# Transformer block: cross-attention, self-attention and gated experts over 32 sequences

A Trainium2 kernel in raw Bass, and a series of changes to it. Each change is traced through the code, then its result is given.

The kernel runs three stages over 1024 tokens: cross-attention to a 257-row context, self-attention, and nine gated experts. Each stage gives every engine its own instruction stream, and counted semaphores order the streams. Cross-attention walks 16 pairs of sequences: the sync queue loads context into two halves of `raw`, the scalar and vector engines split it into `c_hi` and `c_lo`, and the tensor engine forms keys, values, scores and weighted sums in PSUM. Self-attention is a pipeline over eight 128-token tiles, in which step `it` works on tiles `it` to `it - 3` and shares the PSUM buffers `pw` and `pt` among them. The experts stage works on two halves of the tokens and stores each finished tile from one of two halves of `y`.

## The inputs

The reference program's inputs, by name, type and shape:

~~~text
x: float32 [32, 32, 512]
ctx_1024: float32 [32, 257, 512]
mask_1x1xSxS2_ff0: float32 [1, 1, 32, 257]
L0_xattn_Wq: float32 [512, 512]
L0_xattn_bq: float32 [512]
L0_xattn_Wk: float32 [512, 512]
L0_xattn_bk: float32 [512]
L0_xattn_Wv: float32 [512, 512]
L0_xattn_bv: float32 [512]
L0_xattn_Wo: float32 [512, 512]
L0_xattn_bo: float32 [512]
L0_attn_Wqkv: float32 [1536, 512]
L0_attn_bqkv: float32 [1536]
L0_attn_Wproj: float32 [512, 512]
L0_attn_bproj: float32 [512]
L0_attn_qn_w: float32 [32]
L0_attn_kn_w: float32 [32]
L0_ffn_mix_kernel: float32 [3, 512]
L0_ffn_W1: float32 [9, 512, 128]
L0_ffn_b1: float32 [9, 128]
L0_ffn_W2: float32 [9, 128, 512]
L0_ffn_b2: float32 [9, 512]
L0_ffn_Wo1: float32 [512, 128]
L0_ffn_bo1: float32 [128]
L0_ffn_Wo2: float32 [128, 9]
L0_ffn_bo2: float32 [9]
L0_ffn_gamma: float32 [512]
L0_ffn_beta: float32 [512]
~~~

## The kernel

This version passes the check below. Parts that the changes do not touch are left out, as marked.

~~~python
import numpy as np
import concourse.bass as bass
from concourse import mybir
from contextlib import ExitStack
F32 = mybir.dt.float32
F32R = mybir.dt.float32r
I32 = mybir.dt.int32
ALU = mybir.AluOpType
ACT = mybir.ActivationFunctionType
AX = mybir.AxisListType
P = 128
D = 512
H, HD = 16, 32
B, S = 32, 32
T = B * S
NT = T // P
CT = D // P
SK = 257
SM = 256
NPAIR = B // 2
E = 9
DM = P
SCALE = 1.0 / float(np.sqrt(HD))
LN_EPS = 1e-5
RMS_EPS = 1e-6
BIG = 3.0e38
def need(eng, sem, value):
    if isinstance(value, (int, np.integer)) and value <= 0:
        return
    eng.wait_ge(sem, value)
class Chain:
    def __init__(self, eng, sem, start=0):
        self.eng, self.sem, self.start, self.k = eng, sem, start, 0
# ... lines 34 to 44 left out
def build(nc, io, out):
    ctx = ExitStack()
    with ctx:
        def sb(name, shape, dt=F32, c=ctx):
            return c.enter_context(nc.sbuf_tensor(name, shape, dt))
        def sem(name, c=ctx):
            return c.enter_context(nc.semaphore(name))
# ... lines 52 to 55 left out
        O_T = sb("O_T", [P, CT, T])
# ... lines 57 to 59 left out
        experts(nc, io, out, x_nat, ident, ln3, O_T, raw)
def three(eng, out, a_hi, a_lo, b_hi, b_lo, first, last):
    eng.matmul(out, a_hi, b_hi, start=first, stop=False)
    eng.matmul(out, a_lo, b_hi, start=False, stop=False)
    return eng.matmul(out, a_hi, b_lo, start=False, stop=last)
def cross_attention(nc, io, x_nat, ident, O_T, raw, w_in):
    with ExitStack() as ctx:
        def sb(name, shape, dt=F32):
            return ctx.enter_context(nc.sbuf_tensor(name, shape, dt))
        def ps(name, shape):
            return ctx.enter_context(nc.psum_tensor(name, shape, F32))
        def sem(name):
            return ctx.enter_context(nc.semaphore(name))
# ... lines 73 to 76 left out
        KW = SM + 2
# ... lines 78 to 82 left out
        V = sb("V", [P, 4, D])
        masked = sb("masked", [P, 2, CT, SK])
        probs = sb("probs", [P, 2, CT, SK])
        P_T = sb("P_T", [P, 2, 2, D])
        Qd_hi = [sb(f"Qd_hi{j}", [P, CT, P], F32R) for j in range(2)]
        Qd_lo = [sb(f"Qd_lo{j}", [P, CT, P], F32R) for j in range(2)]
        Q_T = sb("Q_T", [P, CT, T])
        mask = sb("mask", [P, SK])
        bq, bk = sb("bq", [P, CT]), sb("bk", [P, CT])
        tail = sb("tail", [P, CT, B])
# ... lines 93 to 97 left out
        same_head = sb("same_head", [P, P])
        same_q = sb("same_q", [P, S])
        q_b_hi, q_b_lo = sb("q_b_hi", [P, CT, S], F32R), sb("q_b_lo", [P, CT, S])
        stats, mv = sb("stats", [P, NT, 6]), sb("mv", [P, NT, 2])
        var, rstd, tmp8 = sb("var", [P, NT]), sb("rstd", [P, NT]), sb("tmp8", [P, NT])
        z = sb("z", [P, 2, D])
        nmax, psum_, rinv = sb("nmax", [P, 2, CT]), sb("psum_", [P, 2, CT]), sb("rinv", [P, 2, CT])
        dtail = sb("dtail", [P, CT, S])
        otail = sb("otail", [P, 2, CT, S])
        pj = [ps(f"pj{i}", [P, D]) for i in range(2)]
        sc = [ps(f"sc{i}", [P, D]) for i in range(2)]
        tp = ps("tp", [P, 2, D])
        po = ps("po", [P, D])
        pb = ps("pb", [P, D])
        x_in, wq_in, wv_in, wk_in, small_in = (sem(n) for n in ("x_in", "wq_in", "wv_in", "wk_in", "small_in"))
        ctx_in = [sem(f"ctx_in{i}") for i in range(2)]
        const_made, z_made, zT_done, zT_hi, zT_lo = (sem(n) for n in ("const_made", "z_made", "zT_done", "zT_hi", "zT_lo"))
        w_hi, w_lo, q_done, q_out = (sem(n) for n in ("w_hi", "w_lo", "q_done", "q_out"))
        tail_done, tail_out, tailT_done, tailT_out = (sem(n) for n in ("tail_done", "tail_out", "tailT_done", "tailT_out"))
        bias_made, dve_step = sem("bias_made"), sem("dve_step")
        ctx_hi, ctx_lo, kv_done, k_hi, k_lo, v_out = (sem(n) for n in ("ctx_hi", "ctx_lo", "kv_done", "k_hi", "k_lo", "v_out"))
        k_tail, q_hi, q_lo, qd_made = (sem(n) for n in ("k_tail", "q_hi", "q_lo", "qd_made"))
        ident_made, heads_made = sem("ident_made"), sem("heads_made")
        s_done, masked_made, exp_done, rinv_made, probs_made = (sem(n) for n in ("s_done", "masked_made", "exp_done", "rinv_made", "probs_made"))
        dt_made, pb_done, ot_made, tr_done, pt_act, pt_dve, pv_done, o_out = (
            sem(n) for n in ("dt_made", "pb_done", "ot_made", "tr_done", "pt_act", "pt_dve", "pv_done", "o_out"))
        s_seen, q_hi_seen = sem("s_seen"), sem("q_hi_seen")
        block = ctx.enter_context(nc.Block())
        @block.sync
        def _(eng):
            eng.dma_start(x_nat[:, :, :], io["x"]).then_inc(x_in, 16)
            eng.dma_start(raw[:, 0, :], io["wq"]).then_inc(wq_in, 16)
            eng.dma_start(bq[:, :], io["bq"]).then_inc(small_in, 16)
            eng.dma_start(bk[:, :], io["bk"]).then_inc(small_in, 16)
            eng.dma_start(tail[:, :, :], io["tail"]).then_inc(small_in, 16)
            for h in range(4):
                eng.dma_start(mask[h * S:(h + 1) * S, :], io["mask"]).then_inc(small_in, 16)
            eng.dma_start(raw[:, 1, :], io["wk"]).then_inc(wk_in, 16)
            eng.wait_ge(w_lo, 1)
            eng.dma_start(raw[:, 0, :], io["wv"]).then_inc(wv_in, 16)
            eng.wait_ge(w_lo, 2)
            eng.dma_start(raw[:, 1, :], io["ctx"][1]).then_inc(ctx_in[1], 16)
            eng.wait_ge(w_lo, 3)
            eng.dma_start(raw[:, 0, :], io["ctx"][0]).then_inc(ctx_in[0], 16)
            with eng.Fori(1, NT) as i:
                for p in range(2):
                    n = 2 * i + p
                    eng.wait_ge(ctx_lo, n - 1)
                    eng.dma_start(raw[:, p, :], io["ctx"][n]).then_inc(ctx_in[p], 16)
            for p in range(2):
                eng.wait_ge(ctx_lo, NPAIR - 1 + p)
                eng.dma_start(raw[:, p, :], io["w5"][p]).then_inc(w_in[p], 16)
        @block.gpsimd
        def _(eng):
            eng.memset(ident[:, :], 0.0).then_inc(const_made, 1)
            eng.wait_ge(const_made, 1)
            eng.affine_select(out=ident[:, :], in_=ident[:, :], compare_op=ALU.not_equal, fill=1.0,
                              base=0, pattern=[[-1, P]], channel_multiplier=1).then_inc(ident_made, 1)
            eng.wait_ge(heads_made, 9)
            eng.wait_ge(q_out, 8)
            def q_blocks(n, j):
                b = 2 * n + j
                cols = bass.ds(b * S, S)
                need(eng, qd_made, 2 * b)
                eng.tensor_copy(q_b_hi[:, :, :], Q_T[:, :, cols]).then_inc(q_hi, 1)
                eng.wait_ge(q_hi, b + 1)
                eng.sem_inc(q_hi_seen, 1)
                eng.tensor_tensor(q_b_lo[:, :, :], Q_T[:, :, cols], q_b_hi[:, :, :].bitcast(F32), ALU.subtract).then_inc(q_lo, 1)
                need(eng, s_done, 4 * (b - 1))
                eng.wait_ge(q_lo, b + 1)
                for Qd, q in ((Qd_hi, q_b_hi[:, :, :].bitcast(F32)), (Qd_lo, q_b_lo)):
                    eng.tensor_tensor(Qd[j][:, :, :].rearrange("p g (h s) -> p g h s", h=4),
                                      q[:, :, :].unsqueeze(2).broadcast_to([P, CT, 4, S]),
                                      same_head[:, :].rearrange("p (h s) -> p h s", h=4).unsqueeze(1).broadcast_to([P, CT, 4, S]),
                                      ALU.mult).then_inc(qd_made, 1)
            def pair(n):
                need(eng, s_done, 8 * n)
                if isinstance(n, int) and n == 0:
                    eng.wait_ge(tailT_out, 5)
                for j in range(2):
                    for K, kt in ((K_hi, kt_hi), (K_lo, kt_lo)):
                        eng.tensor_copy(K[:, :, j, SM:KW],
                                        kt[:, :, bass.ds(2 * n + j, 1)].broadcast_to([P, CT, 2])).then_inc(k_tail, 1)
                q_blocks(n, 0)
                q_blocks(n, 1)
            pair(0)
            pair(1)
            with eng.Fori(1, NT) as i:
                pair(2 * i)
                pair(2 * i + 1)
        @block.tensor
        def _(eng):
# ... lines 190 to 228 left out
            def k_tile(n, p, g):
                if g == 0:
                    eng.wait_ge(ctx_lo, n + 1)
                if g < 2:
                    need(eng, v_out, 4 * n - 1 + g)
                    if isinstance(n, int) and n == 0:
                        eng.wait_ge(q_out, 7 + g)
                else:
                    eng.wait_ge(k_lo, 4 * n + g - 1)
                for c in range(CT):
                    mm = three(eng, pj[g % 2][:, :], wk_hi[:, c, g * P:(g + 1) * P], wk_lo[:, c, g * P:(g + 1) * P],
                               c_hi[p][:, c, :], c_lo[p][:, c, :], c == 0, c == CT - 1)
                mm.then_inc(kv_done, 1)
            def v_tile(n, p, t):
                if t < 2:
                    eng.wait_ge(k_lo, 4 * n + 3 + t)
                else:
                    eng.wait_ge(v_out, 4 * n + t - 1)
                for c in range(CT):
                    mm = three(eng, pj[t % 2][:, :], c_hi[p][:, c, t * P:(t + 1) * P], c_lo[p][:, c, t * P:(t + 1) * P],
                               wv_hi[:, c, :], wv_lo[:, c, :], c == 0, c == CT - 1)
                mm.then_inc(kv_done, 1)
            def scores(n, j):
                eng.wait_ge(k_lo, 4 * n + 4)
                eng.wait_ge(k_tail, 4 * n + 2 * j + 2)
                eng.wait_ge(qd_made, 2 * (2 * n + j + 1))
                for g in range(CT):
                    need(eng, masked_made, 8 * n + 4 * j + g - 1)
                    three(eng, sc[g % 2][:, 0:KW], Qd_hi[j][:, g, :], Qd_lo[j][:, g, :],
                          K_hi[:, g, j, :], K_lo[:, g, j, :], True, True).then_inc(s_done, 1)
            def transposes(n, j):
                b = 2 * n + j
                eng.wait_ge(probs_made, 4 * (b + 1))
                need(eng, pt_act, b)
                need(eng, pt_dve, b)
                for k in range(2):
                    for g in range(CT):
                        mm = eng.transpose(tp[:, k, g * P:(g + 1) * P], probs[:, j, g, k * P:(k + 1) * P], ident[:, :])
                mm.then_inc(tr_done, 1)
                eng.wait_ge(dt_made, b + 1)
                need(eng, ot_made, b)
                eng.matmul(pb[:, 0:P], same_head[:, :], dtail[:, :, :].rearrange("p g s -> p (g s)"),
                           start=True, stop=True).then_inc(pb_done, 1)
            def weighted_sum(n, j):
                b = 2 * n + j
                eng.wait_ge(pt_act, b + 1)
                eng.wait_ge(pt_dve, b + 1)
                eng.wait_ge(v_out, 4 * (n + 1))
                need(eng, o_out, 4 * b)
# ... lines 278 to 309 left out
        def _(eng):
# ... lines 311 to 316 left out
            def z_hi(t):
                eng.wait_ge(zT_done, t + 1)
                split_hi(c_hi[t // 4][:, :, t % 4 * P:(t % 4 + 1) * P],
                         tp[:, t % 2, :].rearrange("p (c n) -> p c n", c=CT)).then_inc(zT_hi, 1)
            def q_evac(k):
                eng.wait_ge(q_done, k + 1)
# ... lines 323 to 338 left out
            for i in range(2):
                eng.wait_ge(tail_done, i + 1)
                eng.activation(tail_nat[:, i, :], sc[i][0:B, :], ACT.Copy).then_inc(tail_out, 1)
            eng.wait_ge(tailT_out, 1)
            split_hi(kt_hi[:, :, :], kt32[:, :, :]).then_inc(tailT_out, 1)
            def ctx_split(n, p, i):
                eng.wait_ge(ctx_in[p], 16 * (i + 1))
                need(eng, kv_done, 8 * (n - 1))
                if isinstance(n, int) and n < 2:
                    eng.wait_ge(q_done, 4 * (n + 1))
                split_hi(c_hi[p][:, :, :], raw[:, p, :].rearrange("p (c n) -> p c n", c=CT)).then_inc(ctx_hi, 1)
            def k_evac(n, g):
                eng.wait_ge(kv_done, 8 * n + g + 1)
                if g == 0:
                    need(eng, s_done, 8 * n)
                eng.activation(K_hi[:, g, :, 0:SM], pj[g % 2][:, :].rearrange("p (j n) -> p j n", j=2),
                               ACT.Identity, bias=bk[:, g:g + 1]).then_inc(k_hi, 1)
            def v_evac(n, t):
                eng.wait_ge(kv_done, 8 * n + 5 + t)
                if t == 0:
                    need(eng, pv_done, 2 * n)
                eng.activation(V[:, t, :], pj[t % 2][:, :], ACT.Copy).then_inc(v_out, 1)
            def exps(n, j):
                b = 2 * n + j
                need(eng, tr_done, b - 1)
                need(eng, dt_made, b - 1)
                for g in range(CT):
                    eng.wait_ge(masked_made, 4 * b + g + 1)
                    eng.activation(probs[:, j, g, :], masked[:, j, g, :], ACT.Exp, bias=nmax[:, j, g:g + 1],
                                   scale=-1.0, accum_out=psum_[:, j, g:g + 1]).then_inc(exp_done, 1)
            def pt_evac(n, j):
                b = 2 * n + j
                eng.wait_ge(tr_done, b + 1)
                need(eng, pv_done, b - 1)
                eng.activation(P_T[:, j, 0, :], tp[:, 0, :], ACT.Copy).then_inc(pt_act, 1)
            def pair(n, p, i, first, last):
                k_evac(n, 0)
                if not first:
                    pt_evac(n - 1, 1)
                for g in range(1, CT):
                    k_evac(n, g)
                v_evac(n, 0)
                exps(n, 0)
                v_evac(n, 1)
                if not last:
                    ctx_split(n + 1, 1 - p, i + p)
                exps(n, 1)
                v_evac(n, 2)
                pt_evac(n, 0)
                v_evac(n, 3)
            ctx_split(0, 0, 0)
            pair(0, 0, 0, True, False)
            pair(1, 1, 0, False, False)
            with eng.Fori(1, NT - 1) as i:
                pair(2 * i, 0, i, False, False)
                pair(2 * i + 1, 1, i, False, False)
            pair(NPAIR - 2, 0, NT - 1, False, False)
            pair(NPAIR - 1, 1, NT - 1, False, True)
            pt_evac(NPAIR - 1, 1)
        @block.vector
        def _(eng):
# ... lines 400 to 452 left out
            eng.tensor_copy(vt[:, :, :], tails_T[:, 1]).then_inc(tailT_out, 1)
            def ctx_split(n, p):
                eng.wait_ge(ctx_hi, n + 1)
                split_lo(c_lo[p][:, :, :], raw[:, p, :].rearrange("p (c n) -> p c n", c=CT), c_hi[p][:, :, :]).then_inc(ctx_lo, 1)
            def k_evac(n, g):
                eng.wait_ge(k_hi, 4 * n + g + 1)
                eng.scalar_tensor_tensor(out=K_lo[:, g, :, 0:SM], in0=pj[g % 2][:, :].rearrange("p (j n) -> p j n", j=2),
                                         scalar=bk[:, g:g + 1], in1=K_hi[:, g, :, 0:SM].bitcast(F32),
                                         op0=ALU.add, op1=ALU.subtract).then_inc(k_lo, 1)
            def mask_max(n, j):
                b = 2 * n + j
                need(eng, exp_done, 4 * (b - 1))
                for g in range(CT):
                    eng.wait_ge(s_done, 4 * b + g + 1)
                    eng.sem_inc(s_seen, 1)
                    eng.tensor_tensor_reduce(masked[:, j, g, :], sc[g % 2][:, 0:SK], mask[:, :], -1.0, BIG,
                                             ALU.add, ALU.min, nmax[:, j, g:g + 1]).then_inc(masked_made, 1)
            def normalise(n, j):
                b = 2 * n + j
                eng.wait_ge(exp_done, 4 * (b + 1))
                eng.reciprocal(rinv[:, j, :], psum_[:, j, :]).then_inc(rinv_made, 1)
                eng.wait_ge(rinv_made, b + 1)
                for g in range(CT):
                    eng.tensor_scalar(probs[:, j, g, :], probs[:, j, g, :], rinv[:, j, g:g + 1], None,
                                      ALU.mult).then_inc(probs_made, 1)
                eng.wait_ge(probs_made, 4 * (b + 1))
                need(eng, pb_done, b)
                eng.tensor_tensor(dtail[:, :, :], same_q[:, :].unsqueeze(1).broadcast_to([P, CT, S]),
                                  probs[:, j, :, SM:SK].broadcast_to([P, CT, S]), ALU.mult).then_inc(dt_made, 1)
            def pt_evac(n, j):
                b = 2 * n + j
                eng.wait_ge(tr_done, b + 1)
                need(eng, pv_done, b - 1)
                eng.tensor_copy(P_T[:, j, 1, :], tp[:, 1, :]).then_inc(pt_dve, 1)
                eng.wait_ge(pb_done, b + 1)
                need(eng, o_out, 4 * (b - 1))
                eng.tensor_tensor(otail[:, j, :, :], pb[:, 0:P].rearrange("p (g s) -> p g s", g=CT),
                                  vt[:, :, bass.ds(b, 1)].broadcast_to([P, CT, S]), ALU.mult).then_inc(ot_made, 1)
            def o_evac(n, j):
                b = 2 * n + j
                eng.wait_ge(pv_done, b + 1)
                eng.wait_ge(ot_made, b + 1)
                for h in range(4):
                    r = slice(h * S, (h + 1) * S)
                    eng.tensor_tensor(O_T[r, :, bass.ds(b * S, S)], po[r, :].rearrange("p (g n) -> p g n", g=CT)[:, :, r],
                                      otail[r, j, :, :], ALU.add).then_inc(o_out, 1)
            def pair(n, p, first, last):
                k_evac(n, 0)
                if not first:
                    pt_evac(n - 1, 1)
                k_evac(n, 1)
                if not first:
                    o_evac(n - 1, 0)
                k_evac(n, 2)
                if not first:
                    o_evac(n - 1, 1)
                k_evac(n, 3)
                mask_max(n, 0)
                if not last:
                    ctx_split(n + 1, 1 - p)
                mask_max(n, 1)
                normalise(n, 0)
                pt_evac(n, 0)
                normalise(n, 1)
            ctx_split(0, 0)
            pair(0, 0, True, False)
            pair(1, 1, False, False)
            with eng.Fori(1, NT - 1) as i:
                pair(2 * i, 0, False, False)
                pair(2 * i + 1, 1, False, False)
            pair(NPAIR - 2, 0, False, False)
            pair(NPAIR - 1, 1, False, True)
# ... lines 525 to 535 left out
def row_on_all(v):
    return v.unsqueeze(0).broadcast_to([P, v.shape[0]])
def self_attention(nc, io, x_nat, ident, O_T, raw, w_in, ln3):
    with ExitStack() as ctx:
        def sb(name, shape, dt=F32):
            return ctx.enter_context(nc.sbuf_tensor(name, shape, dt))
        def ps(name, shape):
            return ctx.enter_context(nc.psum_tensor(name, shape, F32))
        def sem(name):
            return ctx.enter_context(nc.semaphore(name))
# ... lines 546 to 584 left out
        def has(it, lag):
            return not isinstance(it, int) or 0 <= it - lag < NT
        block = ctx.enter_context(nc.Block())
        @block.sync
        def _(eng):
            for name, dst in (("bv", bv[:, :]), ("bo", bo[:, :]), ("bqkv", bqkv[:, :, :].rearrange("p a n -> p (a n)")),
                              ("bproj", bproj[:, :]), ("qn", qk_w[:, 0, :]), ("kn", qk_w[:, 1, :])):
                eng.dma_start(dst, io[name] if name == "bv" else row_on_all(io[name])).then_inc(small_in, 16)
            for i in range(2, 5):
                eng.wait_ge(wlo, i - 1)
                eng.dma_start(raw[:, i % 2, :], io["w5"][i]).then_inc(w_in[i % 2], 16)
        @block.gpsimd
        def _(eng):
            eng.wait_ge(small_in, 6 * 16)
            def body(it):
                if has(it, 0):
                    cols = bass.ds(it * P, P)
                    need(eng, olo_made, it)
                    eng.tensor_tensor(o_b[:, :, :], O_T[:, :, cols], bv[:, :].unsqueeze(2).broadcast_to([P, CT, P]),
                                      ALU.add).then_inc(ob_made, 1)
                    eng.wait_ge(ob_made, it + 1)
                    need(eng, wo_done, it)
                    eng.sem_inc(pool_seen, 1)
                    eng.tensor_copy(o_hi[:, :, :], o_b[:, :, :]).then_inc(ohi_made, 1)
                    eng.wait_ge(ohi_made, it + 1)
                    eng.tensor_tensor(o_lo[:, :, :], o_b[:, :, :], o_hi[:, :, :].bitcast(F32), ALU.subtract).then_inc(olo_made, 1)
                if has(it, 1):
                    u = it - 1
                    eng.wait_ge(qkn_made, u + 1)
                    eng.tensor_tensor(qk[:, :, :].rearrange("p i (h d) -> p i h d", h=H),
                                      qk[:, :, :].rearrange("p i (h d) -> p i h d", h=H),
                                      qk_w[:, :, :].unsqueeze(2).broadcast_to([P, 2, H, HD]), ALU.mult).then_inc(qkw_made, 1)
                if has(it, 0):
                    eng.wait_ge(z2_made, it + 1)
                    eng.sem_inc(pool_seen, 1)
                    eng.tensor_tensor(x_nat[:, bass.ds(it, 1), :], x_nat[:, bass.ds(it, 1), :], bproj[:, :].unsqueeze(1),
                                      ALU.add).then_inc(x1b_made, 1)
            steps(eng, body)
        @block.tensor
        def _(eng):
            def project(out, hi, lo, i):
                for c in range(CT):
                    mm = three(eng, out, hi[:, c, :], lo[:, c, :], w_hi[i][:, c, :], w_lo[i][:, c, :], c == 0, c == CT - 1)
                return mm
            def body(it):
                if has(it, 2):
                    u = it - 2
                    eng.wait_ge(qkw_made, u + 1)
                    need(eng, z2lo_made, u + 2 if has(it, 1) else u + 1)
                    for i in range(2):
                        if i == 1:
                            need(eng, z3T_out, u - 1)
                        for g in range(CT):
                            mm = eng.transpose(pt[i][:, g * P:(g + 1) * P], qk[:, i, g * P:(g + 1) * P], ident[:, :])
                        mm.then_inc(qkT_done, 1)
                if has(it, 3):
                    u = it - 3
                    eng.wait_ge(o2lo_made, u + 1)
                    if isinstance(it, int) and it == 3:
                        eng.wait_ge(wlo, 5)
                    if has(it, 2):
                        eng.wait_ge(qk_out, 2 * (u + 2))
                    else:
                        eng.wait_ge(x2_made, u)
                    project(pw[0][:, :], o2_hi, o2_lo, 4).then_inc(proj_done, 1)
                if has(it, 0):
                    if isinstance(it, int):
                        eng.wait_ge(wlo, 1 + 4 * (it == 2))
                    eng.wait_ge(olo_made, it + 1)
                    need(eng, x2_made, it - 2)
                    if has(it, 2):
                        eng.wait_ge(qk_out, 2 * (it - 1))
                    else:
                        need(eng, x1_made, it)
                    project(pw[0][:, :], o_hi, o_lo, 0).then_inc(wo_done, 1)
                if has(it, 2):
                    u = it - 2
                    eng.wait_ge(qT_out, u + 1)
                    eng.wait_ge(kT_out, u + 1)
                    need(eng, o2lo_made, u)
                    eng.sem_inc(pe_seen, 1)
                    for g in range(CT):
                        for b in range(4):
                            for r in range(4):
                                rows, cols = slice(r * HD, (r + 1) * HD), slice(b * S, (b + 1) * S)
                                mm = eng.matmul(pa[cols, r, g * S:(g + 1) * S], q_T[rows, g, cols], k_T[rows, g, cols],
                                                start=True, stop=True)
                    mm.then_inc(s_done, 1)
                if has(it, 1):
                    u = it - 1
                    eng.wait_ge(z2lo_made, u + 1)
                    for i in range(3):
                        if isinstance(it, int) and it == 1:
                            eng.wait_ge(wlo, i + 2)
                        if i == 0:
                            need(eng, v_out, u)
                        elif i == 1:
                            if has(it, 0):
                                eng.wait_ge(x1_made, it + 1)
                            else:
                                eng.wait_ge(x2_made, it - 2)
                        else:
                            eng.wait_ge(qk_out, 2 * u + 1)
# ... lines 688 to 700 left out
                if has(it, 0):
                    eng.wait_ge(z2_made, it + 1)
                    need(eng, qT_out, it - 1)
                    if not has(it, 2):
                        need(eng, z2lo_made, it)
                    for c in range(CT):
                        mm = eng.transpose(pt[0][:, c * P:(c + 1) * P], z2[:, c * P:(c + 1) * P], ident[:, :])
                    mm.then_inc(z2T_done, 1)
                if has(it, 3):
                    u = it - 3
                    eng.wait_ge(z3_made, u + 1)
                    if has(it, 2):
                        eng.wait_ge(kT_out, u + 2)
                    else:
                        eng.wait_ge(z3T_out, u)
                    for c in range(CT):
                        mm = eng.transpose(pt[1][:, c * P:(c + 1) * P], z3s[:, c * P:(c + 1) * P], ident[:, :])
                    mm.then_inc(z3T_done, 1)
            steps(eng, body)
        @block.scalar
        def _(eng):
            for i in range(5):
                eng.wait_ge(w_in[i % 2], 16 * (i // 2 + 1))
                eng.activation(w_hi[i][:, :, :], raw[:, i % 2, :].rearrange("p (c n) -> p c n", c=CT), ACT.Copy).then_inc(whi, 1)
            def body(it):
                if has(it, 2):
                    u = it - 2
                    eng.wait_ge(qkT_done, 2 * u + 1)
                    need(eng, s_done, u)
                    eng.activation(q_T[:, :, :].rearrange("p g t -> p (g t)"), pt[0][:, :], ACT.Copy).then_inc(qT_out, 1)
                    eng.wait_ge(qkT_done, 2 * u + 2)
                    eng.activation(k_T[:, :, :].rearrange("p g t -> p (g t)"), pt[1][:, :], ACT.Copy).then_inc(kT_out, 1)
                    eng.wait_ge(shifted, u + 1)
                    eng.activation(e[:, :], e[:, :], ACT.Exp).then_inc(e_made, 1)
                if has(it, 1):
                    u = it - 1
                    eng.wait_ge(qk_out, 2 * u + 2)
                    eng.activation(sq[:, :], qk[:, :, :].rearrange("p i n -> p (i n)"), ACT.Square).then_inc(sq_made, 1)
                if has(it, 2):
                    u = it - 2
                    eng.wait_ge(pv_done, u + 1)
                    need(eng, proj_done, u)
                    eng.activation(o2_hi[:, :, :].rearrange("p g (b s) -> p b g s", b=4),
                                   pa[:, :, 0:P].rearrange("p b (g s) -> p b g s", g=CT), ACT.Copy).then_inc(o2hi_made, 1)
                if has(it, 0):
                    eng.wait_ge(z2T_done, it + 1)
                    need(eng, qkv_done, 3 * it)
                    eng.activation(z2_hi[:, :, :].rearrange("p c t -> p (c t)"), pt[0][:, :], ACT.Copy).then_inc(z2hi_made, 1)
                if has(it, 3):
                    u = it - 3
                    eng.wait_ge(z3T_done, u + 1)
                    eng.activation(O_T[:, :, bass.ds(u * P, P)], pt[1][:, :].rearrange("p (c t) -> p c t", c=CT),
                                   ACT.Copy).then_inc(z3T_out, 1)
            steps(eng, body)
        @block.vector
        def _(eng):
# ... lines 757 to 763 left out
            def body(it):
                whole = not isinstance(it, int)
                ch = Chain(eng, step, count["at"] if not whole else count["at"] + (it - 3) * PER_STEP)
                if has(it, 3):
# ... lines 768 to 771 left out
                    ins = eng.tensor_tensor(x_u, pw[0][:, :].unsqueeze(1), x_u, ALU.add)
                    ins.then_inc(x2_made, 1)
                    eng.wait_ge(x2_made, u + 1)
                    need(eng, z3T_done, u)
                    layer_norm(eng, ch, stats, mv, rstd, tmp, x_u, z3s[:, :].unsqueeze(1),
# ... lines 777 to 780 left out
                if has(it, 0):
                    x_t = x_nat[:, bass.ds(it, 1), :]
                    ch.link(eng.tensor_tensor(x_t, x_t, bo[:, :].unsqueeze(1), ALU.add))
                    eng.wait_ge(wo_done, it + 1)
                    eng.tensor_tensor(x_t, pw[0][:, :].unsqueeze(1), x_t, ALU.add).then_inc(x1_made, 1)
                    eng.wait_ge(x1_made, it + 1)
                    need(eng, z2T_done, it)
                    layer_norm(eng, ch, stats, mv, rstd, tmp, x_t, z2[:, :].unsqueeze(1),
# ... lines 789 to 841 left out
            RSQRT = 2 + 3 * 4
            PER_STEP = (3 + RSQRT + 2) + (1 + 3 + RSQRT) + 1 + 3 + (2 + RSQRT)
            steps(eng, body)
def experts(nc, io, out, x_nat, ident, ln3, z_T, raw):
    HT = T // 2
    NH = NT // 2
    EC = 3
    with ExitStack() as ctx:
        def sb(name, shape, dt=F32):
            return ctx.enter_context(nc.sbuf_tensor(name, shape, dt))
        def ps(name, shape):
            return ctx.enter_context(nc.psum_tensor(name, shape, F32))
        def sem(name):
            return ctx.enter_context(nc.semaphore(name))
        BF = mybir.dt.bfloat16
# ... lines 857 to 870 left out
        rank = sb("rank", [P, E])
        gs, key, top = sb("gs", [P, NH, E]), sb("key", [P, NH, E]), sb("top", [P, NH])
        choice = sb("choice", [P, NH, E])
        choice_T, choice_b = sb("choice_T", [E, HT], F32R), sb("choice_b", [E, HT], BF)
        sel = sb("sel", [E, E, P], BF)
        chosen = sb("chosen", [P, 2, HT], BF)
        h = xm[:, 0:2, :]
        z = sb("z3n", [P, 2, D])
        h_hi, h_lo = sb("h_hi", [P, E, HT], F32R), sb("h_lo", [P, E, HT], F32R)
        stats, mv, rstd, tmp = sb("stats3", [P, 6]), sb("mv3", [P, 2]), sb("rstd3", [P, 1]), sb("tmp3", [P, 1])
        ph = [ps(f"ph{i}", [P, D]) for i in range(2)]
        pc = [ps(f"pc{i}", [P, D]) for i in range(2)]
        pg = ps("pg", [P, D])
        py = [ps(f"py{i}", [P, D]) for i in range(2)]
        small_in, w1_in, w2_in = sem("small_in3"), sem("w1_in"), sem("w2_in")
        (whi, wlo, mix_made, xmhi, xmlo, g_done, th_made, gs_done, choice_made, cT_done, cT_out, cb_out, consts, pc_done,
         pc_out, h_done, h_made, hhi, hlo, y_done, y_made, xb_made, zn_made, fin, step) = (
            sem("s3_" + n) for n in (
                "whi wlo mix_made xmhi xmlo g_done th_made gs_done choice_made cT_done cT_out cb_out consts pc_done "
                "pc_out h_done h_made hhi hlo y_done y_made xb_made zn_made fin step").split())
        dve_seen = sem("dve_seen3")
        stored = [sem(f"stored{p}") for p in range(2)]
        block = ctx.enter_context(nc.Block())
        def landing(i):
            return raw[:, i % 2, 0:CT * EC * DM]
        @block.sync
        def _(eng):
            eng.dma_start(y[:, 0, :], io["wo1"]).then_inc(small_in, 16)
            for name, dst in (("mixw", mixw[:, :, :].rearrange("p a c -> p (a c)")), ("wo2", wo2[:, :]), ("b1", b1[:, :]),
                              ("bo1", bo1[:, :]), ("b2", b2)):
                eng.dma_start(dst, io[name]).then_inc(small_in, 16)
            for name, dst in (("bo2", bo2[:, :]), ("gamma", gamma[:, :]), ("beta", beta[:, :])):
                eng.dma_start(dst, row_on_all(io[name])).then_inc(small_in, 16)
            for i in range(3):
                need(eng, wlo, i - 1 + 1 if i >= 2 else 0)
                eng.dma_start(landing(i), io["w1"][i]).then_inc(w1_in, 16)
                eng.wait_ge(w1_in, 16 * (i + 1))
            for i in range(3):
                eng.wait_ge(wlo, i + 3)
                eng.dma_start(landing(i + 3), io["w2"][i]).then_inc(w2_in, 16)
                eng.wait_ge(w2_in, 16 * (i + 1))
            for t in range(NT):
                eng.wait_ge(fin, t + 1)
                eng.dma_start(out[t], y[:, t % 2, :]).then_inc(stored[t % 2], 16)
            for p in range(2):
                eng.wait_ge(stored[p], 16 * NH)
        @block.gpsimd
        def _(eng):
            eng.wait_ge(small_in, 9 * 16)
            for t in range(NT):
                need(eng, y_made, t - 1)
                eng.tensor_scalar(z[:, t % 2, :], x_nat[:, t, :], ln3[:, t, 0:1], ln3[:, t, 1:2],
                                  ALU.subtract, ALU.mult).then_inc(zn_made, 1)
                eng.wait_ge(zn_made, t + 1)
                eng.tensor_tensor(x_nat[:, t, :], x_nat[:, t, :], beta[:, :], ALU.add).then_inc(xb_made, 1)
        @block.tensor
        def _(eng):
            for hf in range(2):
                eng.wait_ge(wlo, 1)
                eng.wait_ge(xmlo, hf + 1)
                for c in range(CT):
                    mm = three(eng, pg[:, :], g_hi[:, c, :], g_lo[:, c, :], xm_hi[:, c, :], xm_lo[:, c, :], c == 0, c == CT - 1)
                mm.then_inc(g_done, 1)
                def hidden(e):
                    k = E * hf + e
                    if hf == 0 and e % EC == 0:
                        eng.wait_ge(wlo, 2 + e // EC)
                    need(eng, h_made, k - 1)
                    for c in range(CT):
                        cols = slice(e % EC * DM, (e % EC + 1) * DM)
                        mm = three(eng, ph[k % 2][:, :], w1_hi[:, e // EC, c, cols], w1_lo[:, e // EC, c, cols],
                                   xm_hi[:, c, :], xm_lo[:, c, :], c == 0, c == CT - 1)
                    mm.then_inc(h_done, 1)
                def spread(e):
                    k = E * hf + e
# ... lines 946 to 963 left out
                for t in range(NH):
# ... lines 965 to 970 left out
                    for e in range(E):
                        if t == 0:
                            eng.wait_ge(hlo, E * hf + e + 1)
                            if hf == 0 and e % EC == 0:
                                eng.wait_ge(wlo, 5 + e // EC)
                        mm = three(eng, py[k % 2][:, :], h_hi[:, e, cols], h_lo[:, e, cols], w2_hi[:, e, :], w2_lo[:, e, :],
                                   False, e == E - 1)
                    mm.then_inc(y_done, 1)
        def w_parts(i, w1, w2):
            if i <= 3:
# ... lines 981 to 985 left out
        def _(eng):
            def w_split(i):
                if i <= 3:
                    eng.wait_ge(w1_in, 16 * i)
                else:
                    eng.wait_ge(w2_in, 16 * (i - 3))
                eng.activation(w_parts(i, w1_hi, w2_hi), raw[:, (i - 1) % 2, 0:w_size(i)], ACT.Copy).then_inc(whi, 1)
            eng.wait_ge(small_in, 9 * 16)
            eng.activation(g_hi[:, :, :], g_raw, ACT.Copy).then_inc(whi, 1)
            for hf in range(2):
                eng.wait_ge(mix_made, 12 * (hf + 1))
                if hf:
                    eng.wait_ge(h_done, E * hf)
                eng.activation(xm_hi[:, :, :], xm[:, :, :], ACT.Copy).then_inc(xmhi, 1)
                if hf == 0:
                    w_split(1)
                    w_split(2)
                eng.wait_ge(g_done, hf + 1)
                eng.activation(th, pg[:, :], ACT.Tanh, bias=bo1[:, 0:1]).then_inc(th_made, 1)
                if hf == 0:
                    w_split(3)
                    eng.wait_ge(consts, 2)
                    eng.activation(b2_hi[:, :], b2, ACT.Copy).then_inc(consts, 1)
                eng.wait_ge(cT_done, hf + 1)
                if hf:
                    eng.wait_ge(y_done, NH)
                eng.activation(choice_T[:, :], pg[0:E, :], ACT.Copy).then_inc(cT_out, 1)
                for e in range(E):
                    k = E * hf + e
                    eng.wait_ge(pc_done, k + 1)
                    need(eng, h_made, k - 1)
                    eng.activation(chosen[:, k % 2, :], pc[k % 2][:, :], ACT.Copy).then_inc(pc_out, 1)
                    eng.wait_ge(h_made, k + 1)
                    if hf:
                        eng.wait_ge(y_done, NH)
                    eng.activation(h_hi[:, e, :], h[:, k % 2, :], ACT.Copy).then_inc(hhi, 1)
                    if hf == 0 and e in (1, 3, 5):
                        w_split(4 + e // 2)
        @block.vector
        def _(eng):
# ... lines 1026 to 1041 left out
            def xm_split(hf):
                eng.wait_ge(xmhi, hf + 1)
                eng.tensor_tensor(xm_lo[:, :, :], xm[:, :, :], xm_hi[:, :, :].bitcast(F32), ALU.subtract).then_inc(xmlo, 1)
# ... lines 1045 to 1054 left out
            for hf in range(2):
# ... lines 1056 to 1071 left out
                for e in range(E):
                    k = E * hf + e
                    eng.wait_ge(pc_out, k + 1)
                    eng.wait_ge(h_done, k + 1)
                    need(eng, hlo, k - 1)
                    eng.scalar_tensor_tensor(out=h[:, k % 2, :], in0=ph[k % 2][:, :], scalar=b1[:, e:e + 1],
                                             in1=chosen[:, k % 2, :], op0=ALU.add, op1=ALU.mult).then_inc(h_made, 1)
                    eng.wait_ge(hhi, k + 1)
                    eng.tensor_tensor(h_lo[:, e, :], h[:, k % 2, :], h_hi[:, e, :].bitcast(F32), ALU.subtract).then_inc(hlo, 1)
                    if hf == 0 and e in (1, 3, 5):
                        w_split(4 + e // 2)
                if hf == 0:
                    eng.wait_ge(hlo, E)
                    mix(1)
                for t in range(NH):
                    if hf == 0 and t == 1:
                        xm_split(1)
                    k = NH * hf + t
                    eng.wait_ge(y_done, k + 1)
                    need(eng, stored[k % 2], 16 * (k // 2))
                    y_t = y[:, k % 2, :]
                    eng.wait_ge(zn_made, k + 1)
                    eng.tensor_tensor(y_t, py[k % 2][:, :], z[:, k % 2, :], ALU.add).then_inc(y_made, 1)
                    eng.wait_ge(y_made, k + 1)
                    ch.link(layer_norm(eng, ch, stats, mv, rstd, tmp, y_t, y_t, dve_seen))
                    ch.link(eng.tensor_tensor(y_t, y_t, gamma[:, :], ALU.mult))
                    eng.wait_ge(xb_made, k + 1)
                    eng.tensor_tensor(y_t, y_t, x_nat[:, k, :], ALU.add).then_inc(fin, 1)
def kernel(**inputs):
    import concourse.bacc as bacc
    from concourse.bass_utils import run_bass_kernel_spmd
    nc = bacc.Bacc("TRN2", target_bir_lowering=False, num_devices=1)
# ... lines 1104 to 1106 left out
    def cols(b):
        return b.reshape(-1, P).T
    ctx = a["ctx_1024"]
    laid = {
        "x": a["x"].reshape(NT, P, D).transpose(1, 0, 2),
        "ctx": ctx[:, :SM].reshape(NPAIR, 2 * SM, CT, P).transpose(0, 3, 2, 1).reshape(NPAIR, P, CT * 2 * SM),
        "tail": ctx[:, SM].reshape(B, CT, P).transpose(2, 1, 0),
# ... lines 1114 to 1127 left out
    io = {k: nc.dram_tensor(k + "_dram", v.shape, mybir.dt.from_np(v.dtype), kind="ExternalInput").ap() for k, v in laid.items()}
    out = nc.dram_tensor("out_dram", (NT, P, D), F32, kind="ExternalOutput").ap()
# ... lines 1130 to 1133 left out
~~~

## The check

Each version is built for the chip and then run in the instruction-level simulator with its race detector on. The run must end, and the outputs must be finite and agree with the reference within bounds. A version can fail by a data race (a PSUM bank conflict among them), a semaphore race, a deadlock, NaN or inf, wrong values, a read of memory that it has not written, or a refusal by the build. The simulator fills memory that was never written with NaN and refuses most reads of bytes that still belong to an earlier tile.

## Change 1, to the kernel above

~~~diff
--- before.py
+++ after.py
@@ -644,8 +644,6 @@
                         eng.wait_ge(wlo, 5)
                     if has(it, 2):
                         eng.wait_ge(qk_out, 2 * (u + 2))
-                    else:
-                        eng.wait_ge(x2_made, u)
                     project(pw[0][:, :], o2_hi, o2_lo, 4).then_inc(proj_done, 1)
                 if has(it, 0):
                     if isinstance(it, int):
~~~

The change removes the tensor engine's wait on `x2_made` before `project(pw[0], o2_hi, o2_lo, 4)` in the step where `has(it, 2)` is false. Two things are to be checked: whether the vector engine's `x2_made` add has read the previous tile from `pw[0]` before this `project` writes it, and whether the remaining `o2lo_made` wait orders `o2_hi` and `o2_lo` before it.

`NT` is 8, so `has(it, 3)` without `has(it, 2)` holds only at `it` = 10, with `u` = 7. The previous `project` into `pw[0]` was issued at `it` = 9 for `u` = 6. At that step `has(it, 0)` and `has(it, 1)` are false, so neither the `o_hi` projection nor the three projections of `z2` used the bank after it. Its reader is `eng.tensor_tensor(x_u, pw[0][:, :].unsqueeze(1), x_u, ALU.add)`, which raises `x2_made` to 7. The vector engine waits for that 7 before the `layer_norm` into `z3s`. Still at step 9, the tensor engine runs `eng.wait_ge(z3_made, u + 1)`, a wait for 7, ahead of its `z3s` transposes. The `project` of step 10 comes later in the same stream, so the read of tile 6 lies before it.

For the operands, `eng.wait_ge(o2lo_made, u + 1)` still asks for 8, the count of tile 7. The removed line asked for `x2_made` at 7, raised by an add on tile 6 that depends on neither `o2_hi` nor `o2_lo` of tile 7. It ordered nothing about them, and the wait that does is unchanged.

Verdict: it passes the check.

Result: the version passed the check.

## Change 2, on top of change 1

~~~diff
--- before.py
+++ after.py
@@ -644,6 +644,8 @@
                         eng.wait_ge(wlo, 5)
                     if has(it, 2):
                         eng.wait_ge(qk_out, 2 * (u + 2))
+                    else:
+                        eng.wait_ge(x2_made, u)
                     project(pw[0][:, :], o2_hi, o2_lo, 4).then_inc(proj_done, 1)
                 if has(it, 0):
                     if isinstance(it, int):
@@ -709,8 +711,6 @@
                     eng.wait_ge(z3_made, u + 1)
                     if has(it, 2):
                         eng.wait_ge(kT_out, u + 2)
-                    else:
-                        eng.wait_ge(z3T_out, u)
                     for c in range(CT):
                         mm = eng.transpose(pt[1][:, c * P:(c + 1) * P], z3s[:, c * P:(c + 1) * P], ident[:, :])
                     mm.then_inc(z3T_done, 1)
~~~

The change restores the `x2_made` wait before `project` and removes the `z3T_out` wait before the `z3s` transposes where `has(it, 2)` is false. Two things are to be checked: whether the `z3_made` wait places the k_T copy's read of `pt[1]` before these transposes, and whether the scalar engine's copy of the previous tile from `pt[1]` to `O_T` is ordered before them.

The affected step is `it` = 10, with `u` = 7. In step 9 the `qk` transposes with `i` = 1 fill `pt[1]`, and the scalar engine copies it to `k_T`, raising `kT_out` to 8. Before the `z3s` transposes of tile 6, the tensor engine waits in that same step for `kT_out` at `u + 2` = 8. The `k_T` read is therefore behind the tensor engine before step 10, whatever `z3_made` adds.

Those tile 6 transposes refill `pt[1]` and raise `z3T_done` to 7. The scalar engine's copy to `O_T` then reads `pt[1]` and raises `z3T_out` to 7; it is the last block of the scalar step, after the `o2_hi` copy of tile 7. In step 10 the tensor engine waits for `o2lo_made` 8, `x2_made` 7 and `z3_made` 8. On the way to `z3_made` 8 the vector engine asks for `z3T_done` 7, which says the transposes finished, not the copy. The remaining wait on `z3T_out`, `need(eng, z3T_out, u - 1)`, asked only for 6.

The new transposes can thus write `pt[1]` during the copy. The Trainium skill, "PSUM — Partial Sum Buffer", says the hardware does not arbitrate two engines on one bank and quadrant.

Verdict: it fails with a data race.

Result: the version failed with a data race.

~~~text
PsumBankConflict: PSUM bank conflict (core 0): PE WRITE(pt1) and the earlier Activation READ(pt1) both use PSUM bank 3, partitions 0-31, and nothing orders them: the earlier instruction is Activation instruction #387 and engine PE is only synchronized with Activation instructions through #386. Two engines may not access one 2048-byte PSUM bank within the same 32-partition quadrant at the same time, reads included and whether or not their bytes overlap (here partitions 0-127 on Activation and 0-127 on PE): the bank is one single-ported RAM per partition and the hardware does not arbitrate. On trn2 the NEFF runs to completion and NRT reports TRAINIUM_NC_ERROR_TYPE_PSUM_COLLISION (NRT_EXEC_COMPLETED_WITH_ERR, code 1004), a colliding read can return corrupted data and a colliding Activation or DVE write is mostly dropped; measured for every pairing of a PE write, an Activation read or write and a DVE read or write in one block, clean across quadrants and across banks. Order the two with a semaphore wait, or put them on different banks. (neuron-cc's scheduler fences such pairs, in a pass concourse does not run; Tile serializes the accesses to each PSUM bank.)
[cut]
~~~

## Change 3, to the kernel above

~~~diff
--- before.py
+++ after.py
@@ -884,12 +884,11 @@
         py = [ps(f"py{i}", [P, D]) for i in range(2)]
         small_in, w1_in, w2_in = sem("small_in3"), sem("w1_in"), sem("w2_in")
         (whi, wlo, mix_made, xmhi, xmlo, g_done, th_made, gs_done, choice_made, cT_done, cT_out, cb_out, consts, pc_done,
-         pc_out, h_done, h_made, hhi, hlo, y_done, y_made, xb_made, zn_made, fin, step) = (
+         pc_out, h_done, h_made, hhi, hlo, y_done, y_made, xb_made, zn_made, fin, stored, step) = (
             sem("s3_" + n) for n in (
                 "whi wlo mix_made xmhi xmlo g_done th_made gs_done choice_made cT_done cT_out cb_out consts pc_done "
-                "pc_out h_done h_made hhi hlo y_done y_made xb_made zn_made fin step").split())
+                "pc_out h_done h_made hhi hlo y_done y_made xb_made zn_made fin stored step").split())
         dve_seen = sem("dve_seen3")
-        stored = [sem(f"stored{p}") for p in range(2)]
         block = ctx.enter_context(nc.Block())
         def landing(i):
             return raw[:, i % 2, 0:CT * EC * DM]
@@ -911,9 +910,8 @@
                 eng.wait_ge(w2_in, 16 * (i + 1))
             for t in range(NT):
                 eng.wait_ge(fin, t + 1)
-                eng.dma_start(out[t], y[:, t % 2, :]).then_inc(stored[t % 2], 16)
-            for p in range(2):
-                eng.wait_ge(stored[p], 16 * NH)
+                eng.dma_start(out[t], y[:, t % 2, :]).then_inc(stored, 16)
+            eng.wait_ge(stored, 16 * NT)
         @block.gpsimd
         def _(eng):
             eng.wait_ge(small_in, 9 * 16)
@@ -1088,7 +1086,8 @@
                         xm_split(1)
                     k = NH * hf + t
                     eng.wait_ge(y_done, k + 1)
-                    need(eng, stored[k % 2], 16 * (k // 2))
+                    if k >= 2:
+                        eng.wait_ge(stored, 16 * (k - 1))
                     y_t = y[:, k % 2, :]
                     eng.wait_ge(zn_made, k + 1)
                     eng.tensor_tensor(y_t, py[k % 2][:, :], z[:, k % 2, :], ALU.add).then_inc(y_made, 1)
~~~

The change replaces the two `stored` semaphores, one per half of `y`, with a single one that counts all output stores. Two things are to be checked: whether `stored` at `16 * (k - 1)` proves that the store of tile `k - 2` has finished reading `y[:, k % 2, :]`, and whether the final wait for `16 * NT` covers every store.

At `k` = 2 the vector engine waits for `stored` at `16 * (k - 1)` = 16 and then overwrites `y[:, 0, :]`, the half that store 0 reads. Store 0 is issued after `fin` 1 and store 1 after `fin` 2. Tile 1's last add raises `fin` to 2 before the vector engine reaches `k` = 2. The sync queue waits for nothing else between the two `dma_start` lines, so both stores can be in flight while that wait is pending, and both now add to `stored`.

The Trainium skill, "DMA: Bandwidth & Descriptors", says the 16 is a sum of single increments from engines that finish independently, and that two transfers in flight on one semaphore can fill the count together. Ten increments from store 0 and six from store 1 make 16 while six engines still read tile 0. The threshold can be met by either store's progress, so it does not prove store 0 finished.

The closing wait is for `16 * NT` = 128, the full total of eight stores, and so covers all of them. It does not protect the half of `y` reused meanwhile, and `out[0]` can receive bytes of tile 2.

Verdict: it fails with a semaphore race.

Result: the version failed with a semaphore race.

~~~text
SemaphoreRace: SP (I-4557) increments semaphore 217:s3_stored from 16 to 32 and is not ordered after DVE (I-5571)'s wait for it >= 16, which can be met by SP (I-4555) (incremented it to 16) and also by this update: on hardware the wait may pass after either.
~~~
